# A change to a kernel

A Trainium2 kernel in Tile for eight cores. Each change is traced through the code before it is run; then its result is given, and at the end why.

## The reference

~~~python
import numpy as np
import jax
import jax.numpy as jnp
def _softmax(x, axis=-1):
    return jax.nn.softmax(x, axis=axis)
def _gelu(x):
    return jax.nn.gelu(x, approximate=True)
def _silu(x):
    return jax.nn.silu(x)
def _sigmoid(x):
    return jax.nn.sigmoid(x)
def _layernorm(x, axis=-1, eps=1e-05):
    m = jnp.mean(x, axis=axis, keepdims=True)
    v = jnp.var(x, axis=axis, keepdims=True)
    return (x - m) / jnp.sqrt(v + eps)
def _scatter_add(tgt, idx, src, axis=0):
    return tgt.at[idx].add(src)
def _segment_sum(src, seg, n):
    return jax.ops.segment_sum(src, seg, n)
kernel_name = 'mk_macaron_d1_jaxref_r4_6ec191'
def setup_float32(seed: int=0):
    np.random.seed(seed)
    _w = jnp.asarray
    def _L0_attn_setup():
        import jax, jax.numpy as jnp
        import numpy as np
        import math
        D_MODEL = 256
        NUM_HEADS = 16
        HEAD_DIM = D_MODEL // NUM_HEADS
        key = jax.random.key(0)
        k_x, k_qkv, k_o = jax.random.split(key, 3)
        B, S = (2, 512)
        x = jax.random.normal(k_x, (B, S, D_MODEL), dtype=jnp.float32)
        sigma_qkv = math.sqrt(2.0 / (D_MODEL + 3 * D_MODEL))
        w_qkv = jax.random.truncated_normal(k_qkv, -3.0, 3.0, (3 * D_MODEL, D_MODEL), dtype=jnp.float32) * sigma_qkv
        sigma_o = math.sqrt(2.0 / (D_MODEL + D_MODEL))
        w_out = jax.random.truncated_normal(k_o, -3.0, 3.0, (D_MODEL, D_MODEL), dtype=jnp.float32) * sigma_o
        return {'x': x, 'w_qkv': w_qkv, 'w_out': w_out}
    _L0_attn_in = _L0_attn_setup()
    def _L0_ffn_setup():
        import jax, jax.numpy as jnp
        import numpy as np
        K = 2
        key = jax.random.key(0)
        ks = jax.random.split(key, 9)
        B, S, D, O, E = (4, 256, 256, 256, 8)
        sc = 0.02
        return {'x': jax.random.normal(ks[0], (B, S, D), dtype=jnp.float32), 'gate_w': jax.random.normal(ks[1], (D, E), dtype=jnp.float32) * sc, 'gate_b': jax.random.normal(ks[2], (E,), dtype=jnp.float32) * sc, 'w1': jax.random.normal(ks[3], (E, D, O), dtype=jnp.float32) * sc, 'b1': jax.random.normal(ks[4], (E, O), dtype=jnp.float32) * sc, 'w2': jax.random.normal(ks[5], (E, O, O), dtype=jnp.float32) * sc, 'b2': jax.random.normal(ks[6], (E, O), dtype=jnp.float32) * sc, 'w3': jax.random.normal(ks[7], (E, O, O), dtype=jnp.float32) * sc, 'b3': jax.random.normal(ks[8], (E, O), dtype=jnp.float32) * sc}
    _L0_ffn_in = _L0_ffn_setup()
    _d = {'L0_attn_x': _L0_attn_in['x'], 'L0_attn_w_qkv': _L0_attn_in['w_qkv'], 'L0_attn_w_out': _L0_attn_in['w_out'], 'L0_ffn_gate_w': _L0_ffn_in['gate_w'], 'L0_ffn_gate_b': _L0_ffn_in['gate_b'], 'L0_ffn_w1': _L0_ffn_in['w1'], 'L0_ffn_b1': _L0_ffn_in['b1'], 'L0_ffn_w2': _L0_ffn_in['w2'], 'L0_ffn_b2': _L0_ffn_in['b2'], 'L0_ffn_w3': _L0_ffn_in['w3'], 'L0_ffn_b3': _L0_ffn_in['b3']}
    _x0 = _d['L0_attn_x']
    _d['L0_attn_x'] = jax.random.normal(jax.random.fold_in(jax.random.key(0), 1), (1, 4096, 256), dtype=_x0.dtype)
    del _x0
    return _d
def reference_float32(L0_attn_x, L0_attn_w_qkv, L0_attn_w_out, L0_ffn_gate_w, L0_ffn_gate_b, L0_ffn_w1, L0_ffn_b1, L0_ffn_w2, L0_ffn_b2, L0_ffn_w3, L0_ffn_b3):
    def _L0_attn_ref(x, w_qkv, w_out):
        import jax, jax.numpy as jnp
        import numpy as np
        import math
        D_MODEL = 256
        NUM_HEADS = 16
        HEAD_DIM = D_MODEL // NUM_HEADS
        B, S, _ = x.shape
        qkv = jnp.einsum('bsi,oi->bso', x, w_qkv)
        q, k, v = jnp.split(qkv, 3, axis=-1)
        def to_heads(t):
            return t.reshape(B, S, NUM_HEADS, HEAD_DIM).transpose(0, 2, 1, 3)
        q, k, v = (to_heads(q), to_heads(k), to_heads(v))
        scale = 1.0 / math.sqrt(HEAD_DIM)
        logits = jnp.einsum('bhsd,bhtd->bhst', q, k) * scale
        mask = jnp.tril(jnp.ones((S, S), dtype=bool))
        neg_inf = jnp.finfo(jnp.float32).min
        logits = jnp.where(mask, logits, neg_inf)
        probs = jax.nn.softmax(logits, axis=-1)
        probs = probs * mask.astype(probs.dtype)
        out = jnp.einsum('bhst,bhtd->bhsd', probs, v)
        out = out.transpose(0, 2, 1, 3).reshape(B, S, D_MODEL)
        return jnp.einsum('bsi,oi->bso', out, w_out)
    def _L0_ffn_ref(x, gate_w, gate_b, w1, b1, w2, b2, w3, b3):
        import jax, jax.numpy as jnp
        import numpy as np
        K = 2
        E = gate_w.shape[-1]
        logits = jnp.einsum('bsd,de->bse', x, gate_w) + gate_b
        probs = jax.nn.softmax(logits, axis=1)
        vals, idx = jax.lax.top_k(probs, K)
        h = jax.nn.relu(jnp.einsum('bsd,edo->ebso', x, w1) + b1[:, None, None, :])
        h = jax.nn.relu(jnp.einsum('ebso,eop->ebsp', h, w2) + b2[:, None, None, :])
        y = jax.nn.relu(jnp.einsum('ebso,eop->ebsp', h, w3) + b3[:, None, None, :])
        onehot = jax.nn.one_hot(idx, E, dtype=x.dtype)
        w_tok = jnp.einsum('bske,bsk->bse', onehot, vals)
        ind = onehot.max(axis=2)
        v = jnp.einsum('ebso,bse->eo', y, w_tok)
        out = jnp.einsum('bse,eo->bso', ind, v)
        return out
    x = L0_attn_x
    x = x + 0.5 * _L0_ffn_ref(_layernorm(x, axis=-1), L0_ffn_gate_w, L0_ffn_gate_b, L0_ffn_w1, L0_ffn_b1, L0_ffn_w2, L0_ffn_b2, L0_ffn_w3, L0_ffn_b3)
    x = x + _L0_attn_ref(_layernorm(x, axis=-1), L0_attn_w_qkv, L0_attn_w_out)
    x = x + 0.5 * _L0_ffn_ref(_layernorm(x, axis=-1), L0_ffn_gate_w, L0_ffn_gate_b, L0_ffn_w1, L0_ffn_b1, L0_ffn_w2, L0_ffn_b2, L0_ffn_w3, L0_ffn_b3)
    return x
_drawn_inputs = setup_float32
def setup_float32(seed=0):
    import zlib
    import numpy as np
    out = dict(_drawn_inputs(seed))
    spreads = {}
    factors = {'L0_ffn_gate_w': 8.0,
     'L0_ffn_gate_b': 8.0,
     'L0_ffn_w1': 8.0,
     'L0_ffn_b1': 8.0,
     'L0_ffn_w2': 8.0,
     'L0_ffn_b2': 8.0,
     'L0_ffn_w3': 8.0,
     'L0_ffn_b3': 8.0}
    for name, (base, spread) in spreads.items():
        noise = np.random.default_rng([zlib.crc32(name.encode()), seed]).standard_normal(out[name].shape)
        drawn = base * np.exp(spread * noise) if base else spread * noise
        out[name] = jnp.asarray(drawn.astype(out[name].dtype))
    for name, factor in factors.items():
        out[name] = (out[name] * factor).astype(out[name].dtype)
    return out
def setup_inputs():
    return {k: jnp.asarray(v).astype(jnp.bfloat16) for k, v in setup_float32(0).items()}
def reference(**inputs):
    out = reference_float32(**{k: v.astype(jnp.float32) for k, v in inputs.items()})
    return jax.tree.map(lambda v: v.astype(jnp.bfloat16), out)
~~~

## The kernel

This version passes the check below. Parts that the changes do not touch are left out, as marked.

~~~python
from contextlib import ExitStack
from concourse import mybir
import concourse.bass as bass
BF = mybir.dt.bfloat16
F = mybir.dt.float32
U32 = mybir.dt.uint32
ACT = mybir.ActivationFunctionType
ALU = mybir.AluOpType
AX = mybir.AxisListType
ENG = mybir.EngineType
G = [list(range(8))]
EPS = 1e-5
THR = 3.5
MS = {ENG.PE, ENG.Activation, ENG.DVE}
def input_shard_spec():
    return {}
def kernel(tc, ins, outs):
    nc = tc.nc
    out = outs[0]
    ins = {n: t[tuple([slice(None)] * len(t.shape))] for n, t in ins.items()}
    x = ins["L0_attn_x"]
    wq, wo = ins["L0_attn_w_qkv"], ins["L0_attn_w_out"]
    def exchange(*items):
        with tc.collective(replica_groups=G, shared_outs=[d for d, _, _, _ in items], sems=len(items)) as cc:
            incs = [cc.remote_dma_broadcast_einops(d, s, remote_sem=sem, **{mode: pat}) for (d, s, mode, pat), sem in zip(items, cc.sems)]
            for (d, _, _, _), sem, inc in zip(items, cc.sems, incs):
                cc.wait_inc(sem, inc, acquire=[d])
    with tc.sbuf_pool(name="const", bufs=1) as cp, tc.sbuf_pool(name="work", bufs=2) as wp:
        PS = {}
        def open_psum(**sizes):
            PS["stack"] = ExitStack()
            for n, k in sizes.items():
                PS[n] = PS["stack"].enter_context(tc.psum_pool(name="ps" + n, bufs=k, reuse_waits="tile"))
        def close_psum():
            PS.pop("stack").close()
        open_psum(L=3, O=1, M=1)
        def L(shape, dt=F):
            return PS["L"].tile(shape, dt, name="lg", tag="lg")
        def M(shape, dt=F):
            return PS["M"].tile(shape, dt, name="mm", tag="mm")
        cache = {}
        def C(shape, dt, name):
            if name not in cache:
                cache[name] = cp.tile(shape, dt, name=name)
            return cache[name]
        pid = nc.scalar.partition_id()
        xb = cp.tile([128, 4, 256], BF, name="xb")
        xv = x[0].rearrange("(c r p) d -> p r c d", r=8, p=128)
        nc.scalar.dma_start(out=xb[:], in_=xv[:, bass.ds(pid, 1), :, :].rearrange("p r c d -> p (r c) d"))
        w = cp.tile([128, 8, 3, 2, 256], BF, name="w")
        bnat = cp.tile([128, 3, 256], BF, name="bnat")
        nc.vector.memset(bnat[:].bitcast(U32), 0)
        gwb = cp.tile([128, 2, 8], BF, name="gwb")
        b3bc = cp.tile([128, 8, 256], BF, name="b3bc")
        gbb = cp.tile([8, 1], BF, name="gbb")
        for i in range(3):
            nc.sync.dma_start(out=bnat[:8, i, :], in_=ins["L0_ffn_b%d" % (i + 1)])
        wqn = cp.tile([128, 6, 256], BF, name="wqn")
        won = cp.tile([128, 2, 256], BF, name="won")
# ... lines 60 to 71 left out
        identf = cp.tile([128, 128], F, name="identf")
        nc.gpsimd.memset(identf[:], 0.0)
        nc.gpsimd.affine_select(out=identf[:], in_=identf[:], pattern=[[-1, 128]], compare_op=ALU.not_equal, fill=1.0, base=0, channel_multiplier=1)
        ident = cp.tile([128, 128], BF, name="ident")
        mhalf = cp.tile([128, 4], F, name="mhalf")
        epst = cp.tile([128, 1], F, name="epst")
        ones = cp.tile([128, 128], BF, name="ones")
        zeros = cp.tile([128, 384], BF, name="zeros")
        ones8f = cp.tile([8, 128], F, name="ones8f")
# ... lines 81 to 86 left out
        blk = cp.tile([128, 128], BF, name="blk")
# ... lines 88 to 91 left out
        oneh = cp.tile([128, 8, 128], BF, name="oneh")
        nc.gpsimd.tensor_copy(out=oneh[:], in_=identf[:, :8].unsqueeze(2).to_broadcast([128, 8, 128]))
        cap = cp.tile([128, 128], BF, name="cap")
        nc.gpsimd.memset(cap[:], 3.0e38)
        nc.gpsimd.affine_select(out=cap[:], in_=cap[:], pattern=[[1, 128]], compare_op=ALU.is_ge, fill=0.0, base=0, channel_multiplier=-1)
        gbf = cp.tile([8, 1], F, name="gbf")
        bT = cp.tile([128, 3, 2, 8], F, name="bT")
        x1 = cp.tile([128, 4, 256], F, name="x1")
        x2 = cp.tile([128, 4, 256], F, name="x2")
        x2b = cp.tile([128, 4, 256], BF, name="x2b")
        hTb = cp.tile([128, 2, 512], BF, name="hTb")
        hTl = cp.tile([128, 2, 512], BF, name="hTl")
        y = cp.tile([128, 4, 8, 256], BF, name="y")
        lt = cp.tile([128, 4, 8], F, name="lt")
        lT = cp.tile([8, 512], F, name="lT")
        x2all = cp.tile([128, 4, 8, 256], BF, name="x2all")
        wqT = cp.tile([128, 2, 2, 2, 128], BF, name="wqT")
        wvT = cp.tile([128, 2, 256], BF, name="wvT")
        woT = cp.tile([128, 2, 256], BF, name="woT")
        QK, V = [], []
        for c in range(4):
            QK.append(cp.tile([128, 2, 8, 128], BF, name="QK%d" % c))
            V.append(cp.tile([128, 8, 48], BF, name="V%d" % c))
# ... lines 115 to 117 left out
        Os = [cp.tile([128, 8, 32], BF, name="Os%d" % c) for c in range(4)]
        at = [cp.tile([128, 8, 32], BF, name="at%d" % c) for c in range(4)]
        stat1 = cp.tile([8, 1, 2], F, name="stat1")
        stat2 = cp.tile([8, 4, 2], F, name="stat2")
        safe = cp.tile([1, 1], mybir.dt.int32, name="safe")
        h32 = cp.tile([128, 4, 256], F, name="h32")
        for t in (C([128, 4, 128], BF, "indT1"), C([128, 256], BF, "vh1"), C([128, 256], BF, "vh2"), C([128, 4, 8, 128], BF, "iall")):
            nc.gpsimd.memset(t[:].bitcast(U32), 0)
        def act_copy(o, i):
            nc.scalar.activation(out=o, in_=i, func=ACT.Copy)
        def dve_copy(o, i):
            nc.vector.tensor_copy(out=o, in_=i)
        def warm(k, n="M"):
            p = M([128, 384]) if n == "M" else PS[n].tile([128, 384], F, name="ov")
            for _ in range(k):
                nc.tensor.matmul(p[:], lhsT=zeros[:, :128], rhs=zeros[:], start=True, stop=True)
        def ln_mv(srcs):
            n = len(srcs)
            st = wp.tile([128, 4, 6], F, name="st", bufs=4)
            mv = wp.tile([128, 4, 2], F, name="mv", bufs=4)
            for t in range(n):
                nc.vector.bn_stats(out=st[:, t, :], in_=srcs[t])
            for t in range(n):
                nc.vector.bn_aggr(out=mv[:, t, :], in_=st[:, t, :])
            return mv
        def ln_rs(mv, n, on_pool):
            rs = wp.tile([128, 4], F, name="rs", bufs=4)
            if on_pool:
                nc.gpsimd.tensor_scalar(out=rs[:, :n], in0=mv[:, :n, 1], scalar1=EPS, scalar2=None, op0=ALU.add)
                nc.gpsimd.tensor_tensor(out=rs[:, :n], in0=rs[:, :n], in1=mhalf[:, :n], op=ALU.pow)
            else:
                lv = wp.tile([128, 4], F, name="lv", bufs=4)
                nc.scalar.activation(out=lv[:, :n], in_=mv[:, :n, 1], func=ACT.Ln, bias=epst[:])
                nc.scalar.activation(out=rs[:, :n], in_=lv[:, :n], func=ACT.Exp, scale=-0.5)
            return rs
        def ln_apply(dst, src, mv, rs, t):
            nc.vector.tensor_scalar(out=dst, in0=src, scalar1=mv[:, t, 0:1], scalar2=rs[:, t : t + 1], op0=ALU.subtract, op1=ALU.mult)
        def mlp(t0, nt, split):
# ... lines 156 to 158 left out
            def l12(e, layer):
                fused = split and nt == 1 and layer == 1 and e >= 6
                def mm(p, half=None):
                    src = hTb[:, :, c0 : c0 + n] if layer == 0 else hs[e, 0][:]
                    if half is not None:
# ... lines 164 to 168 left out
                    for m in range(2):
                        if fused:
                            nc.tensor.matmul(p[:, m * n : (m + 1) * n], lhsT=bnat[:, layer, m * 128 : (m + 1) * 128], rhs=oneh[:, e, :n], start=True, stop=False)
                        for k in range(2):
                            nc.tensor.matmul(p[:, m * n : (m + 1) * n], lhsT=w[:, e, layer, k, m * 128 : (m + 1) * 128], rhs=src[:, k, :], start=k == 0 and not fused, stop=k == 1)
                def ev(p):
                    h = wp.tile([128, 2, n], BF, name="h%d" % layer, tag="h%d_%d" % (layer, n), bufs=3)
                    if fused:
                        nc.scalar.activation(out=h[:].rearrange("p m t -> p (m t)"), in_=p[:, : 2 * n], func=ACT.Relu)
                    for m in range(0 if fused else 2):
                        bias = bT[:, layer, m, e : e + 1]
                        src = p[:, m * n : (m + 1) * n]
                        if split and not (layer == 1 and e in dve2):
                            nc.scalar.activation(out=h[:, m, :], in_=src, func=ACT.Relu, bias=bias)
                        else:
                            nc.vector.tensor_scalar(out=h[:, m, :], in0=src, scalar1=bias, scalar2=0.0, op0=ALU.add, op1=ALU.max)
                    hs[e, layer] = h
                return layer, e, mm, ev
            def l3(e, ts):
                def mm(p):
                    h = hs[e, 1]
                    for t in ts:
                        for k in range(2):
                            nc.tensor.matmul(p[:, (t - ts[0]) * 256 : (t - ts[0] + 1) * 256], lhsT=h[:, k, t * 128 : (t + 1) * 128], rhs=w[:, e, 2, k, :], start=k == 0, stop=k == 1)
                def ev(p):
                    for t in ts[::2]:
                        tt = min(2, nt - t)
                        nc.vector.scalar_tensor_tensor(out=y[:, t0 + t : t0 + t + tt, e, :], in0=p[:, (t - ts[0]) * 256 : (t - ts[0] + tt) * 256].rearrange("p (t o) -> p t o", t=tt), scalar=-1.0, in1=b3bc[:, e, :].unsqueeze(1).to_broadcast([128, tt, 256]), op0=ALU.mult, op1=ALU.min)
                return 2 if ts[-1] == nt - 1 else 3, e, mm, ev
            steps = []
            for s in range(10):
                if s < 8:
                    steps.append(l12(s, 0))
                if 1 <= s < 9:
                    steps.append(l12(s - 1, 1))
                if s == 9 and nt == 4:
                    steps += [l3(7, (0, 1)), l3(7, (2, 3))]
                elif s >= 2:
                    steps.append(l3(s - 2, range(nt)))
            return steps
        def run_mlp(steps, ps, cols):
            for layer, e, mm, ev in steps:
                p = ps([128, cols])
                mm(p)
                ev(p)
                yield layer, e
        def tr_mm(p, hsrc):
            for k in range(2):
                nc.tensor.transpose(p[:, k, :], hsrc[:, k * 128 : (k + 1) * 128], identf[:])
        def tr_lo(p, c):
            sl = slice(c * 128, (c + 1) * 128)
            nc.vector.tensor_tensor(out=hTl[:, :, sl], in0=p, in1=hTb[:, :, sl], op=ALU.subtract)
        def tr_hl(ps, hsrc, c, act):
            p = ps([128, 2, 128])[:]
            tr_mm(p, hsrc)
            (act_copy if act else dve_copy)(hTb[:, :, c * 128 : (c + 1) * 128], p)
            tr_lo(p, c)
        def gate1(ps, c0, n):
            p = ps([128, 512])
            i = 0
            for hh in (hTb, hTl):
                for k in range(2):
                    nc.tensor.matmul(p[:8, :n], lhsT=gwb[:, k, :], rhs=hh[:, k, c0 : c0 + n], start=i == 0, stop=i == 3)
                    i += 1
            nc.vector.tensor_scalar(out=lT[:, c0 : c0 + n], in0=p[:8, :n], scalar1=gbf[:], scalar2=None, op0=ALU.add)
        def gate2(ps, t0, nt):
            p = ps([128, 4, 8])
            for t in range(nt):
                nc.tensor.transpose(p[:, t, :], lT[:, (t0 + t) * 128 : (t0 + t + 1) * 128], identf[:8, :8])
            dve_copy(lt[:, t0 : t0 + nt, :], p[:, :nt, :])
        def stats(stat, c0, n):
            nm = wp.tile([8, 1], F, name="nm")
            ex = wp.tile([8, 512], F, name="ex", bufs=1)
            nc.vector.reduce_max(out=stat[:, 0:1], in_=lT[:, c0 : c0 + n], axis=AX.X)
            nc.vector.tensor_scalar(out=nm[:], in0=stat[:, 0:1], scalar1=-1.0, scalar2=None, op0=ALU.mult)
            nc.scalar.activation(out=ex[:, :n], in_=lT[:, c0 : c0 + n], func=ACT.Exp, bias=nm[:], accum_out=stat[:, 1:2])
        def send_stats(stat, ns, which):
            allst = C([8, 8, 2 * ns], F, "allst%d" % which)
            exchange((allst[:], stat[:].rearrange("p c f -> p (c f)"), "repeat", "R p f -> S p R f"))
            return allst
        def route(ps, which, allst, ns, box):
            av = allst[:].rearrange("p r (c f) -> p (r c) f", f=2)
            mz = wp.tile([8, 2], F, name="mz")
            nmg = wp.tile([8, 1], F, name="nmg")
            ew = wp.tile([8, 8 * ns], F, name="ew")
            nc.vector.reduce_max(out=mz[:, 0:1], in_=av[:, :, 0], axis=AX.X)
            nc.vector.tensor_scalar(out=nmg[:], in0=mz[:, 0:1], scalar1=-1.0, scalar2=None, op0=ALU.mult)
            nc.scalar.activation(out=ew[:], in_=av[:, :, 0], func=ACT.Exp, bias=nmg[:])
            dgm = wp.tile([8, 8], F, name="dgm")
            nc.vector.tensor_scalar(out=dgm[:], in0=identf[:8, :8], scalar1=mz[:, 0:1], scalar2=None, op0=ALU.mult)
            yield
            es = wp.tile([8, 8 * ns], F, name="es")
            zs = wp.tile([8, 1], F, name="zs")
            nc.vector.scalar_tensor_tensor(out=es[:], in0=ew[:], scalar=1.0, in1=av[:, :, 1], op0=ALU.mult, op1=ALU.mult, accum_out=zs[:])
            nc.scalar.activation(out=mz[:, 1:2], in_=zs[:], func=ACT.Ln)
            yield
            dg = wp.tile([8, 8], F, name="dg")
            nc.vector.scalar_tensor_tensor(out=dg[:], in0=identf[:8, :8], scalar=mz[:, 1:2], in1=dgm[:], op0=ALU.mult, op1=ALU.add)
            yield
            if which == 2:
                yield
            p = ps([128, 8])
            nc.tensor.matmul(p[:], lhsT=ones8f[:], rhs=dg[:], start=True, stop=True)
            a = wp.tile([128, 4, 8], F, name="a")
            nc.vector.tensor_tensor(out=a[:], in0=lt[:], in1=p[:].unsqueeze(1).to_broadcast([128, 4, 8]), op=ALU.subtract)
            pr = wp.tile([128, 4, 8], F, name="pr")
            nc.scalar.activation(out=pr[:], in_=a[:], func=ACT.Exp)
            t8 = wp.tile([128, 4, 8], F, name="t8")
            for t in range(4):
                nc.vector.max(out=t8[:, t, :], in_=a[:, t, :])
            ind = wp.tile([128, 4, 8], F, name="ind")
            nc.vector.tensor_tensor(out=ind[:], in0=a[:], in1=t8[:, :, 1:2].to_broadcast([128, 4, 8]), op=ALU.is_ge)
            indr = wp.tile([128, 4, 2, 8], BF, name="indr", bufs=1)
            nc.vector.tensor_scalar(out=indr[:], in0=ind[:].unsqueeze(2).to_broadcast([128, 4, 2, 8]), scalar1=0.5, scalar2=None, op0=ALU.mult)
            yield
            wt = wp.tile([128, 4, 8], F, name="wt")
            nc.vector.scalar_tensor_tensor(out=wt[:], in0=pr[:], scalar=-1.0, in1=ind[:], op0=ALU.mult, op1=ALU.mult)
            whl = wp.tile([128, 4, 8, 2], BF, name="whl", bufs=1)
            nc.vector.tensor_copy(out=whl[:, :, :, 0], in_=wt[:])
            nc.vector.tensor_tensor(out=whl[:, :, :, 1], in0=wt[:], in1=whl[:, :, :, 0], op=ALU.subtract)
            yield
            yield
            box["whl"] = whl
            p = ps([128, 8, 2])
            for t in range(4):
                nc.tensor.matmul(p[:].rearrange("p a b -> p (a b)"), lhsT=ones[:], rhs=whl[:, t].rearrange("p a b -> p (a b)"), start=t == 0, stop=t == 3)
            wsb = wp.tile([128, 8], F, name="wsb")
            nc.vector.tensor_reduce(out=wsb[:], in_=p[:], axis=AX.X, op=ALU.add)
            corr = wp.tile([128, 2, 8], F, name="corr")
            nc.vector.tensor_tensor(out=corr[:], in0=bT[:, 2], in1=wsb[:].unsqueeze(1).to_broadcast([128, 2, 8]), op=ALU.mult)
            box["corr"] = corr
            yield
            indT = C([128, 4, 128], BF, "indT%d" % which)
            p = ps([128, 4, 128], BF)
            for t in range(4):
                nc.tensor.transpose(p[:16, t, :], indr[:, t, :, :].rearrange("p a b -> p (a b)"), ident[:])
            act_copy(indT[:16], p[:16])
            box["indT"] = indT
            if which == 2:
                iall = C([128, 4, 8, 128], BF, "iall")
                exchange((iall[:16], indT[:16], "repeat", "R p c i -> S p c R i"))
            yield
        def vzero():
            p = PS["O"].tile([128, 2, 8, 12], F, name="ov")
            nc.tensor.matmul(p[:].rearrange("p a b c -> p (a b c)"), lhsT=zeros[:, :128], rhs=zeros[:, :192], start=True, stop=False, skip_group_check=True)
            return p
        def vacc(p, whl, e):
            for t in range(4):
                for m in range(2):
                    nc.tensor.matmul(p[:, m, e, 0:2], lhsT=y[:, t, e, m * 128 : (m + 1) * 128], rhs=whl[:, t, e, :], start=False, stop=t == 3, skip_group_check=True)
        def vgather(p, corr, which):
            vr = wp.tile([128, 2, 8], F, name="vr")
            nc.vector.tensor_reduce(out=vr[:], in_=p[:, :, :, 0:2], axis=AX.X, op=ALU.add)
            vs = C([128, 2, 8], F, "vs%d" % which)
            nc.vector.tensor_tensor(out=vs[:], in0=vr[:], in1=corr[:], op=ALU.subtract)
            vall = C([128, 2, 8, 8], F, "vall%d" % which)
            exchange((vall[:], vs[:], "repeat", "R p m e -> S p m R e"))
            return vall
        def vsplit(ps, vall, which):
            vsum = wp.tile([128, 2, 8], F, name="vsum")
            hl = wp.tile([128, 2, 2, 8], BF, name="hl")
            nc.vector.tensor_reduce(out=vsum[:], in_=vall[:].rearrange("p m r e -> p m e r"), axis=AX.X, op=ALU.add)
            nc.vector.tensor_copy(out=hl[:, :, 0, :], in_=vsum[:])
            nc.vector.tensor_tensor(out=hl[:, :, 1, :], in0=vsum[:], in1=hl[:, :, 0, :], op=ALU.subtract)
            vh = C([128, 256], BF, "vh%d" % which)
            for m in range(2):
                p = ps[m]([128, 128], BF)
                nc.tensor.transpose(p[:16], hl[:, m].rearrange("p h e -> p (h e)"), ident[:])
                (act_copy, dve_copy)[m](vh[:16, m * 128 : (m + 1) * 128], p[:16])
            return vh
        def ffn_rest(g, which, allst, ns, box, psr, vp, gap, stride, last=()):
            r = route(psr, which, allst, ns, box)
            ready, done, n = [], 0, 0
            for layer, e in g:
                n += 1
                if layer == 2:
                    ready.append(e)
                if n > gap and (n - gap) % stride == 0 and (which == 1 or "corr" not in box):
                    next(r, 0)
                if "whl" in box and done < len(ready) - 1:
                    vacc(vp, box["whl"], done)
                    done += 1
            while "corr" not in box:
                next(r)
            if which == 1:
                next(r, 0)
            for f in last:
                f()
            while done < 8:
                vacc(vp, box["whl"], done)
                done += 1
            return r
        def wq_tr(k, ps):
            p = ps([128, 6, 128], BF)
            for m in range(6):
                nc.tensor.transpose(p[:, m, :], wqn[:, m, k * 128 : (k + 1) * 128], ident[:])
            sv = p[:, 0:4, :].rearrange("p (j m) (s h d) -> p j m s h d", j=2, h=2, d=16)
            for hh in range(2):
                for j in range(2):
                    act_copy(wqT[:, k, hh, j, :].rearrange("p (m s d) -> p m s d", m=2, d=16), sv[:, j, :, :, hh])
            act_copy(wvT[:, k, :].rearrange("p (m i) -> p m i", m=2), p[:, 4:6, :])
        def wo_tr(ps):
            p = ps([128, 2, 2, 128], BF)
            for k in range(2):
                for m in range(2):
                    nc.tensor.transpose(p[:, k, m, :], won[:, m, k * 128 : (k + 1) * 128], ident[:])
            act_copy(woT[:].rearrange("p k (m i) -> p k m i", m=2), p[:])
        def wo_later():
            wo_tr(M)
            yield
        gr = C([128, 2, 4, 128], BF, "gr")
        fr = C([128, 4], F, "fr")
        def bound():
            p = M([128, 4, 128])
            for i in range(4):
                for k in range(2):
                    nc.tensor.matmul(p[:, i, :], lhsT=wqT[:, k, i // 2, i % 2, :], rhs=wqT[:, k, i // 2, i % 2, :], start=k == 0, stop=k == 1)
            nc.vector.tensor_tensor(out=gr[:, 0], in0=p[:], in1=blk[:].unsqueeze(1).to_broadcast([128, 4, 128]), op=ALU.mult)
            yield
            p = M([128, 4, 128])
            for i in range(4):
                nc.tensor.matmul(p[:, i, :], lhsT=gr[:, 0, i, :], rhs=gr[:, 0, i, :], start=True, stop=True)
            dve_copy(gr[:, 1], p[:])
            yield
            p = M([128, 4, 128])
            for i in range(4):
                nc.tensor.matmul(p[:, i, :], lhsT=gr[:, 1, i, :], rhs=gr[:, 1, i, :], start=True, stop=True)
            g4 = wp.tile([128, 4, 128], F, name="g4", bufs=1)
            gc = wp.tile([128, 4, 128], F, name="gc", bufs=1)
            dve_copy(gc[:], p[:])
            yield
            nc.gpsimd.tensor_tensor(out=g4[:], in0=gc[:], in1=gc[:], op=ALU.mult)
            yield "free"
            nc.vector.reduce_sum(out=fr[:], in_=g4[:], axis=AX.X)
            frb = C([128, 4], BF, "frb")
            dve_copy(frb[:], fr[:])
            yield "free"
            p = M([128, 4])
            nc.tensor.matmul(p[:], lhsT=blk[:], rhs=frb[:], start=True, stop=True)
            fs = wp.tile([128, 2, 2], F, name="fs", bufs=1)
            dve_copy(fs[:].rearrange("p a b -> p (a b)"), p[:])
            ok = wp.tile([128, 2], F, name="ok", bufs=1)
            nc.vector.tensor_tensor(out=ok[:], in0=fs[:, :, 0], in1=fs[:, :, 1], op=ALU.mult)
            okb = wp.tile([128, 2], BF, name="okb", bufs=1)
            nc.vector.tensor_scalar(out=okb[:], in0=ok[:], scalar1=THR, scalar2=None, op0=ALU.is_le)
            oks = C([128, 1], BF, "oks")
            nc.vector.tensor_tensor(out=oks[:], in0=okb[:, 0:1], in1=okb[:, 1:2], op=ALU.mult)
            yield
            p = M([1, 1])
            nc.tensor.matmul(p[:], lhsT=oks[:], rhs=ones[:, 0:1], start=True, stop=True)
            dve_copy(safe[:], p[:])
            yield
        def qkv(px, c, ps, pre):
# ... lines 422 to 424 left out
            hb = wp.tile([128, 256], BF, name="hb", bufs=4)
            ln_apply(hb[:], px[c], mv, rs, 0)
            yield
            p = (ps if pre else M)([128, 2, 128], BF)
            for k in range(2):
                nc.tensor.transpose(p[:, k, :], hb[:, k * 128 : (k + 1) * 128], ident[:])
            hT = wp.tile([128, 2, 128], BF, name="hT")
            (act_copy if pre else dve_copy)(hT[:], p[:])
            yield
            if pre:
# ... lines 435 to 447 left out
            p = PS["O"].tile([128, 256], F, name="ov") if pre else M([128, 256])
# ... lines 449 to 454 left out
        def qk(u, Ps):
            j, T = u
            off = max(0, T - 4 * j)
            lg = L([128, 2, 512])
            wd = 512 - off * 128
            for hh in range(2):
                b = 64 * hh
                nc.tensor.matmul(lg[:, hh, :wd], lhsT=QK[T // 8][b : b + 64, 1, T % 8, :], rhs=QK[j // 2][b : b + 64, 0, 4 * (j % 2) + off : 4 * (j % 2) + 4, :], start=True, stop=True)
            P = wp.tile([128, 2, 512], BF, name="P", bufs=7)
            nc.scalar.activation(out=P[:, :, :wd], in_=lg[:, :, :wd], func=ACT.Exp, scale=0.25)
            Ps[u] = P
        def mask(u, Ps):
            j, T = u
            if T >= 4 * j:
                P = Ps[u]
                nc.vector.tensor_tensor(out=P[:, :, :128], in0=P[:, :, :128], in1=cap[:].unsqueeze(1).to_broadcast([128, 2, 128]), op=ALU.min)
        def pv(u, Ps, ovs, last, first):
            j, T = u
            off = max(0, T - 4 * j)
            if first:
                ovs[j] = PS["O"].tile([128, 4, 2, 48], F, name="ov")
                nc.tensor.matmul(ovs[j][:].rearrange("p a b c -> p (a b c)"), lhsT=zeros[:, :128], rhs=zeros[:], start=True, stop=False, skip_group_check=True)
            P = Ps.pop(u)
# ... lines 478 to 480 left out
            if last:
                r = wp.tile([128, 4, 2], F, name="r")
# ... lines 483 to 527 left out
        def send_out(c):
            exchange((at[c][:], Os[c][:], "rearrange", "R p S f -> S p R f"))
        def piece(c, ps, fast):
            p = ps([128, 2, 128], BF)
            av = at[c][:].rearrange("p r f -> p (r f)")
            for k in range(2):
                nc.tensor.transpose(p[:, k, :], av[:, k * 128 : (k + 1) * 128], ident[:])
            atT = wp.tile([128, 2, 128], BF, name="atT")
            dve_copy(atT[:], p[:])
            yield
            p = ps([128, 256])
            for k in range(2):
                nc.tensor.matmul(p[:], lhsT=atT[:, k, :], rhs=woT[:, k, :], start=k == 0, stop=k == 1)
            nc.vector.tensor_tensor(out=x2[:, c, :], in0=p[:], in1=x1[:, c, :], op=ALU.add)
            mv = ln_mv([x2[:, c, :]])
            rs = ln_rs(mv, 1, not fast)
            nc.gpsimd.tensor_copy(out=x2b[:, c, :], in_=x2[:, c, :])
            exchange((x2all[:, c], x2b[:, c, :], "repeat", "R p f -> S p R f"))
            yield
            if not fast:
                yield "free"
                yield "free"
            h3 = wp.tile([128, 256], F, name="h3")
            ln_apply(h3[:], x2[:, c, :], mv, rs, 0)
            yield "free"
            tr_hl(ps, h3, c, fast)
            yield "solo"
            gate1(ps, c * 128, 128)
            yield
            stats(stat2[:, c], c * 128, 128)
            gate2(ps, c, 1)
            yield
        light, heavy, later = [], [], {}
        def background(slot, full, wide, early):
            if slot and (background.was_heavy or early or not full):
                return
            before, background.was_heavy = background.was_heavy, False
            while light:
# ... lines 566 to 571 left out
                light.pop(0)
            while heavy and not heavy[0]:
                heavy.pop(0)
            if heavy:
                background.was_heavy = True
                p = M([128, 512])
                two = [heavy[0].pop(0) for _ in range(min(2 if wide and not slot else 1, len(heavy[0])))]
                for i, (_, _, mm, _) in enumerate(two):
                    mm(p[:, 256 * i : 256 * i + 256])
                for i, (_, _, _, ev) in enumerate(two):
                    ev(p[:, 256 * i : 256 * i + 256])
            elif full and not before and not slot:
                warm(2)
        background.was_heavy = False
        def pause(k):
            for _ in range(k):
                yield "free"
        def spaced(steps, k):
            for tag in steps:
                yield tag or "solo"
                yield from pause(k)
        def then_experts(c):
            heavy.append(mlp(c, 1, False))
            if c in later:
                light.append(later.pop(c))
            yield "free"
        def finished(j):
            c = j // 2
            if j % 2 == 1:
                send_out(c)
                if c < 3:
                    light.extend([pause(3), piece(c, M, False), then_experts(c)])
        def rest():
            attend(range(8), background, finished)
            while light or any(heavy):
                background(0, True, True, False)
            close_psum()
            open_psum(L=6, O=1, M=1)
            warm(2)
            g = run_mlp(mlp(3, 1, True), L, 256)
            for i, _ in enumerate(piece(3, L, True)):
                if i < 3:
                    warm((2, 9, 1)[i])
                elif i == 3 or i == 4:
                    next(g)
            allst = send_stats(stat2, 4, 2)
            vp = vzero()
            box2 = {}
            r2 = ffn_rest(g, 2, allst, 4, box2, L, vp, 6, 2)
            iall = C([128, 4, 8, 128], BF, "iall")
            vall = vgather(vp, box2["corr"], 2)
            for _ in r2:
                pass
            close_psum()
            open_psum(F=7, V=1)
            def T():
                return PS["F"].tile([128, 2, 256], F, name="fin", tag="fin")
            def added(i):
                p = T()
                nc.tensor.matmul(p[:].rearrange("p j d -> p (j d)"), lhsT=ident[:], rhs=x2all[:, i // 4, 2 * (i % 4) : 2 * (i % 4) + 2, :].rearrange("p j d -> p (j d)"), start=True, stop=False, skip_group_check=True)
                return p
            pre = {i: added(i) for i in (0, 2, 4, 6)}
            dummy = PS["V"].tile([128, 384], F, name="mv", tag="mv")
            for _ in range(1):
                nc.tensor.matmul(dummy[:], lhsT=zeros[:, :128], rhs=zeros[:], start=True, stop=True)
            vh = vsplit((lambda sh, dt: PS["V"].tile(sh, dt, name="mv", tag="mv"), lambda sh, dt: PS["F"].tile(sh, dt, name="fin", tag="fin")), vall, 2)
            ovw = out[0].rearrange("(c r p) d -> p c r d", r=8, p=128)
            for i in range(16):
                c, r = i // 4, 2 * (i % 4)
                p = T() if i % 2 else pre.pop(i)
                for j in range(2):
                    nc.tensor.matmul(p[:, j, :], lhsT=iall[:, c, r + j, :], rhs=vh[:], start=i % 2 == 1, stop=True, skip_group_check=True)
                paired = i >= 4
                if not (paired and i % 2):
                    ot = wp.tile([128, 4, 256], BF, name="ot", bufs=8)
                half = 2 * (paired and i % 2)
                if i % 2:
                    nc.vector.tensor_tensor(out=ot[:, half : half + 2, :], in0=p[:], in1=x2all[:, c, r : r + 2, :], op=ALU.add)
                else:
                    act_copy(ot[:, 0:2, :], p[:])
                if not paired:
                    nc.sync.dma_start(out=ovw[:, c, r : r + 2, :], in_=ot[:, 0:2, :])
                elif i % 2:
                    nc.sync.dma_start(out=ovw[:, c, r - 2 : r + 2, :], in_=ot[:])
                if i % 2 and i + 7 < 16:
                    pre[i + 7] = added(i + 7)
            close_psum()
        def row_max():
            neg = wp.tile([128, 2, 32], BF, name="neg", bufs=1)
            for T in range(32):
                mx = wp.tile([128, 2, 8], F, name="mx")
                for gidx in range(T // 4 + 1):
# ... lines 664 to 669 left out
                    if gidx == T // 4:
                        sc = wp.tile([128, 2, 512], F, name="sc", bufs=1)
                        act_copy(sc[:, :, :wd], src)
                        nc.gpsimd.affine_select(out=sc[:, :, wd - 128 : wd], in_=sc[:, :, wd - 128 : wd], pattern=[[0, 2], [-1, 128]], compare_op=ALU.is_ge, fill=-3.0e38, base=0, channel_multiplier=1)
                        src = sc[:, :, :wd]
                    nc.vector.reduce_max(out=mx[:, :, gidx], in_=src, axis=AX.X)
                m1 = wp.tile([128, 2], F, name="m1")
                nc.vector.reduce_max(out=m1[:], in_=mx[:, :, : T // 4 + 1], axis=AX.X)
                nc.vector.tensor_scalar(out=neg[:, :, T], in0=m1[:], scalar1=-1.0, scalar2=None, op0=ALU.mult)
            for hh in range(2):
                p = M([128, 128], BF)
                nc.tensor.transpose(p[:32, :], neg[:, hh, :], ident[:])
                nt = wp.tile([32, 128], BF, name="nt")
                dve_copy(nt[:], p[:32, :])
                for c in range(4):
                    nc.sync.dma_start(out=QK[c][64 * hh + 16 : 64 * hh + 17, 0, :, :], in_=nt[8 * c : 8 * c + 8, :])
        nc.scalar.preload_act_table_set("natural_log_exp_and_others")
        box1 = {}
        with tc.manual_schedule(engines=MS):
            warm(15, "O")
# ... lines 690 to 692 left out
            for t in range(5):
# ... lines 694 to 696 left out
                if t > 0:
                    ln_apply(h32[:, t - 1, :], xb[:, t - 1, :], mvs[t - 1][0], mvs[t - 1][1], 0)
                    pt.append((L if t < 3 else M)([128, 2, 128])[:] if t < 4 else PS["O"].tile([128, 2, 128], F, name="ov")[:])
                    tr_mm(pt[t - 1], h32[:, t - 1, :])
                    act_copy(hTb[:, :, (t - 1) * 128 : t * 128], pt[t - 1])
                if t == 3:
                    p0 = L([128, 1024])
# ... lines 704 to 706 left out
                tr_lo(pt[t], t)
            p = L([128, 3, 2, 8], BF)
            for i in range(3):
                for m in range(2):
                    nc.tensor.transpose(p[:, i, m, :], bnat[:8, i, m * 128 : (m + 1) * 128], ident[:8, :8])
            act_copy(bT[:], p[:])
            ev0(p0)
            dve_copy(gbf[:], gbb[:])
            g = run_mlp(steps, L, 1024)
            gate1(M, 0, 512)
            next(g)
            gate2(M, 0, 4)
            stats(stat1[:, 0], 0, 512)
            allst = send_stats(stat1, 1, 1)
            vp = vzero()
            ffn_rest(g, 1, allst, 1, box1, M, vp, 3, 2, last=(lambda: wq_tr(0, L), lambda: wq_tr(1, L)))
            vall = vgather(vp, box1["corr"], 1)
            pa, pb, pc = L([128, 2, 512]), L([128, 2, 512]), L([128, 2, 512])
            px = [pa[:, 0, 0:256], pb[:, 0, 0:256], pb[:, 1, 0:256], pc[:, 0, 0:256]]
            for c in range(4):
                nc.tensor.matmul(px[c], lhsT=ident[:], rhs=xb[:, c, :], start=True, stop=False, skip_group_check=True)
            def warm_pc(k):
                for _ in range(k):
                    nc.tensor.matmul(pc[:, 1, :384], lhsT=zeros[:, :128], rhs=zeros[:], start=True, stop=True)
            warm(3)
            box1["vh"] = vsplit((M, lambda sh, dt: PS["O"].tile(sh, dt, name="ov")), vall, 1)
            warm_pc(2)
            for c in range(4):
                nc.tensor.matmul(px[c], lhsT=box1["indT"][:, c, :], rhs=box1["vh"][:], start=False, stop=True, skip_group_check=True)
            warm(6)
            srcs = [px[0]] + [x1[:, c, :] for c in range(1, 4)]
            q = [qkv(srcs, c, L, c < 1) for c in range(4)]
            next(q[0])
            act_copy(x1[:, 1:3, :], pb[:, :, 0:256])
            act_copy(x1[:, 3, :], px[3])
            next(q[0])
            next(q[0])
# ... lines 744 to 746 left out
            next(q[0])
            act_copy(x1[:, 0, :], px[0])
            next(q[1])
            next(q[2])
            next(q[1])
            def others():
                for i in (1, 1, 2, 3, 2, 2, 3, 2, 3, 3, 3):
                    next(q[i])
                    yield
# ... lines 756 to 758 left out
        safe_r = nc.values_load(safe[0:1, 0:1], min_val=0, max_val=128)
        with tc.If(safe_r < 128):
            open_psum(L=3, O=1, M=1)
            row_max()
            rest()
~~~

## The check

Each version is built for the chip and then run in the instruction-level simulator with its race detector on. The run must end, and the outputs must be finite and agree with the reference within bounds. A version can fail by a data race, a semaphore race, a deadlock, NaN or inf, wrong values, a read of memory that it has not written, or a refusal by the build. The simulator fills memory that was never written with NaN and refuses most reads of bytes that still belong to an earlier tile. Tile gives a tile its slot at its first write; tiles of one tag take their slots in the order in which the code first writes them, while other ready work may be reordered; a deadlock over slots is found when the kernel is built.

## Change 1, to the kernel above

~~~diff
--- before.py
+++ after.py
@@ -260,13 +260,13 @@
             es = wp.tile([8, 8 * ns], F, name="es")
             zs = wp.tile([8, 1], F, name="zs")
             nc.vector.scalar_tensor_tensor(out=es[:], in0=ew[:], scalar=1.0, in1=av[:, :, 1], op0=ALU.mult, op1=ALU.mult, accum_out=zs[:])
+            if which == 2:
+                yield
             nc.scalar.activation(out=mz[:, 1:2], in_=zs[:], func=ACT.Ln)
             yield
             dg = wp.tile([8, 8], F, name="dg")
             nc.vector.scalar_tensor_tensor(out=dg[:], in0=identf[:8, :8], scalar=mz[:, 1:2], in1=dgm[:], op0=ALU.mult, op1=ALU.add)
             yield
-            if which == 2:
-                yield
             p = ps([128, 8])
             nc.tensor.matmul(p[:], lhsT=ones8f[:], rhs=dg[:], start=True, stop=True)
             a = wp.tile([128, 4, 8], F, name="a")
@@ -276,19 +276,31 @@
             t8 = wp.tile([128, 4, 8], F, name="t8")
             for t in range(4):
                 nc.vector.max(out=t8[:, t, :], in_=a[:, t, :])
-            ind = wp.tile([128, 4, 8], F, name="ind")
+            ind = wp.tile([128, 4, 8], BF, name="ind", bufs=1)
             nc.vector.tensor_tensor(out=ind[:], in0=a[:], in1=t8[:, :, 1:2].to_broadcast([128, 4, 8]), op=ALU.is_ge)
-            indr = wp.tile([128, 4, 2, 8], BF, name="indr", bufs=1)
-            nc.vector.tensor_scalar(out=indr[:], in0=ind[:].unsqueeze(2).to_broadcast([128, 4, 2, 8]), scalar1=0.5, scalar2=None, op0=ALU.mult)
-            yield
+            yield
+            def indicator():
+                indT = C([128, 4, 128], BF, "indT%d" % which)
+                p = ps([128, 4, 128], BF)
+                for t in range(4):
+                    nc.tensor.transpose(p[:8, t, :], ind[:, t, :], ident[:])
+                act_copy(indT[:8], p[:8])
+                box["indT"] = indT
+                if which == 2:
+                    iall = C([128, 4, 8, 128], BF, "iall")
+                    exchange((iall[:8], indT[:8], "repeat", "R p c i -> S p c R i"))
             wt = wp.tile([128, 4, 8], F, name="wt")
             nc.vector.scalar_tensor_tensor(out=wt[:], in0=pr[:], scalar=-1.0, in1=ind[:], op0=ALU.mult, op1=ALU.mult)
             whl = wp.tile([128, 4, 8, 2], BF, name="whl", bufs=1)
             nc.vector.tensor_copy(out=whl[:, :, :, 0], in_=wt[:])
             nc.vector.tensor_tensor(out=whl[:, :, :, 1], in0=wt[:], in1=whl[:, :, :, 0], op=ALU.subtract)
             yield
-            yield
+            if which == 1:
+                yield
             box["whl"] = whl
+            if which == 2:
+                indicator()
+                yield
             p = ps([128, 8, 2])
             for t in range(4):
                 nc.tensor.matmul(p[:].rearrange("p a b -> p (a b)"), lhsT=ones[:], rhs=whl[:, t].rearrange("p a b -> p (a b)"), start=t == 0, stop=t == 3)
@@ -298,16 +310,9 @@
             nc.vector.tensor_tensor(out=corr[:], in0=bT[:, 2], in1=wsb[:].unsqueeze(1).to_broadcast([128, 2, 8]), op=ALU.mult)
             box["corr"] = corr
             yield
-            indT = C([128, 4, 128], BF, "indT%d" % which)
-            p = ps([128, 4, 128], BF)
-            for t in range(4):
-                nc.tensor.transpose(p[:16, t, :], indr[:, t, :, :].rearrange("p a b -> p (a b)"), ident[:])
-            act_copy(indT[:16], p[:16])
-            box["indT"] = indT
-            if which == 2:
-                iall = C([128, 4, 8, 128], BF, "iall")
-                exchange((iall[:16], indT[:16], "repeat", "R p c i -> S p c R i"))
-            yield
+            if which == 1:
+                indicator()
+                yield
         def vzero():
             p = PS["O"].tile([128, 2, 8, 12], F, name="ov")
             nc.tensor.matmul(p[:].rearrange("p a b c -> p (a b c)"), lhsT=zeros[:, :128], rhs=zeros[:, :192], start=True, stop=False, skip_group_check=True)
@@ -325,25 +330,23 @@
             exchange((vall[:], vs[:], "repeat", "R p m e -> S p m R e"))
             return vall
         def vsplit(ps, vall, which):
-            vsum = wp.tile([128, 2, 8], F, name="vsum")
-            hl = wp.tile([128, 2, 2, 8], BF, name="hl")
-            nc.vector.tensor_reduce(out=vsum[:], in_=vall[:].rearrange("p m r e -> p m e r"), axis=AX.X, op=ALU.add)
-            nc.vector.tensor_copy(out=hl[:, :, 0, :], in_=vsum[:])
-            nc.vector.tensor_tensor(out=hl[:, :, 1, :], in0=vsum[:], in1=hl[:, :, 0, :], op=ALU.subtract)
+            vsum = wp.tile([128, 2, 8], BF, name="vsum")
+            with nc.allow_low_precision("sums are taken in fp32 and rounded once"):
+                nc.vector.tensor_reduce(out=vsum[:], in_=vall[:].rearrange("p m r e -> p m e r"), axis=AX.X, op=ALU.add)
             vh = C([128, 256], BF, "vh%d" % which)
             for m in range(2):
                 p = ps[m]([128, 128], BF)
-                nc.tensor.transpose(p[:16], hl[:, m].rearrange("p h e -> p (h e)"), ident[:])
-                (act_copy, dve_copy)[m](vh[:16, m * 128 : (m + 1) * 128], p[:16])
+                nc.tensor.transpose(p[:8], vsum[:, m], ident[:])
+                (act_copy, dve_copy)[m](vh[:8, m * 128 : (m + 1) * 128], p[:8])
             return vh
-        def ffn_rest(g, which, allst, ns, box, psr, vp, gap, stride, last=()):
+        def ffn_rest(g, which, allst, ns, box, psr, vp, at, last=()):
             r = route(psr, which, allst, ns, box)
             ready, done, n = [], 0, 0
             for layer, e in g:
                 n += 1
                 if layer == 2:
                     ready.append(e)
-                if n > gap and (n - gap) % stride == 0 and (which == 1 or "corr" not in box):
+                if n in at and "indT" not in box or n in at and which == 2 and "corr" not in box:
                     next(r, 0)
                 if "whl" in box and done < len(ready) - 1:
                     vacc(vp, box["whl"], done)
@@ -617,11 +620,9 @@
             allst = send_stats(stat2, 4, 2)
             vp = vzero()
             box2 = {}
-            r2 = ffn_rest(g, 2, allst, 4, box2, L, vp, 6, 2)
+            ffn_rest(g, 2, allst, 4, box2, L, vp, (6, 8, 9, 11, 13, 15, 17, 19))
             iall = C([128, 4, 8, 128], BF, "iall")
             vall = vgather(vp, box2["corr"], 2)
-            for _ in r2:
-                pass
             close_psum()
             open_psum(F=7, V=1)
             def T():
@@ -719,7 +720,7 @@
             stats(stat1[:, 0], 0, 512)
             allst = send_stats(stat1, 1, 1)
             vp = vzero()
-            ffn_rest(g, 1, allst, 1, box1, M, vp, 3, 2, last=(lambda: wq_tr(0, L), lambda: wq_tr(1, L)))
+            ffn_rest(g, 1, allst, 1, box1, M, vp, range(5, 40, 2), last=(lambda: wq_tr(0, L), lambda: wq_tr(1, L)))
             vall = vgather(vp, box1["corr"], 1)
             pa, pb, pc = L([128, 2, 512]), L([128, 2, 512]), L([128, 2, 512])
             px = [pa[:, 0, 0:256], pb[:, 0, 0:256], pb[:, 1, 0:256], pc[:, 0, 0:256]]
~~~

### Trace

1. Hunks in order.
 - Hunk 1, `route`: for `which == 2` the extra `yield` moves from before the `ps([128, 8])` matmul to before the `Ln`.
 - Hunk 2, `route`: `ind` becomes BF with `bufs=1`. `indr` ([128, 4, 2, 8], scaled by 0.5) is deleted. A nested `indicator()` transposes `ind` into `p[:8]`, copies to `indT[:8]`, and for `which == 2` exchanges `iall[:8]`. One yield before `box["whl"]` stays only for `which == 1`.
 - Hunk 3: the old 16-row transpose block goes; `indicator()` runs after `corr` for `which == 1` only.
 - Hunk 4, `vsplit`: the high/low pair `hl` is replaced by one BF `vsum`, and `vh[:8]` is written instead of `vh[:16]`.
 - Hunk 5, `ffn_rest`: `gap, stride` become a container `at`, with a new stepping condition.
 - Hunks 6 and 7: the call sites pass `(6, 8, 9, 11, 13, 15, 17, 19)` and `range(5, 40, 2)`, and the drain of `r2` is removed.

2. Moved `yield`. Could `mz[:, 1:2]` be read before `Ln` writes it? For `which == 2` the resumptions are: 1 ends after `dgm`, 2 after `es` and `zs`, 3 after `Ln`, 4 after `dg`, 5 after `ind`, 6 after `whl`, 7 after `indicator()`, 8 after `corr`. `dg` comes in resumption 4, after `Ln` in 3. It closes there.

3. Trip counts, second FFN. With `nt = 1`, `mlp` builds 8 + 8 + 8 = 24 steps. `piece(3, L, True)` yields at i = 0 to 5, and `next(g)` is called at i = 3 and 4, so `ffn_rest` sees n = 1 to 22. The eight members of `at` give exactly eight resumptions, the last at n = 19, which sets `box["corr"]`. At resumption 7 (n = 17) `indT` enters the box, but the second half of the condition, `n in at and which == 2 and "corr" not in box`, still holds at 19. The generator is left suspended at its yield after `corr`. What follows that yield is `if which == 1:`, so the removed `for _ in r2` loses no instruction.

4. Trip counts, first FFN. With `nt = 4`, there are 8 + 8 + 7 + 2 = 25 steps; one `next(g)` is spent, leaving n = 1 to 24. `at` hits 5, 7, ..., 23. Resumptions for `which == 1`: 1 `dgm`, 2 `es` and `Ln`, 3 `dg`, 4 `ind`, 5 `whl` data, 6 empty, 7 `box["whl"]` and `corr`, 8 `indicator()`. The eighth is at n = 19, and then `"indT" not in box` is false and the second half needs `which == 2`. The later `next(r, 0)` only finishes the generator. `box1["indT"]` is therefore set before its use with `box1["vh"]`.

5. Is every operand legal? `nc.tensor.transpose(p[:8, t, :], ind[:, t, :], ident[:])` takes [128, 8] BF and a BF identity into [8, 128] BF PSUM. The PSUM page of the Trainium skill says transposes write the input dtype, in pairs of 2-byte slots; a run of 128 elements is even, contiguous and starts at t * 256 bytes, so each element lands at its own address. The tile is 1024 bytes per partition, inside one 2 KiB bank. `transpose(p[:8], vsum[:, m], ident[:])` has the same form. `is_ge` gives 0 or 1, exact in BF. The BF `tensor_reduce` sits under `nc.allow_low_precision`. Nothing refuses these.

6. Unwritten rows? The matmuls in the final adds use all 128 partitions: `lhsT=iall[:, c, r + j, :]`, `rhs=vh[:]`, and in the first FFN `box1["indT"][:, c, :]`. Rows 8 to 127 now keep the initial `nc.gpsimd.memset(t[:].bitcast(U32), 0)` over `indT1`, `vh1`, `vh2` and `iall`. Rows 8 to 15 are zero in both factors, so they add zero. `indT2` is not in that memset, but only `indT[:8]` is written and only `indT[:8]` is sent. No NaN enters here.

7. Reuse of `ind` with `bufs=1`: readers are `wt` on DVE and the PE transposes in `indicator()`. In the first FFN the last reader is the eighth resumption; the next tile of the tag is written in the second FFN, much later in every queue. `indicator()` for `which == 2` allocates an `L` tile that `act_copy` reads straight away, with six slots, and the following `ps([128, 8, 2])` is read by the `wsb` reduce. Neither slot is held past its own resumption, so no slot cycle appears. The `iall` exchange now precedes the `vall` exchange on every core in the same order, and it still waits its own increment with `acquire=[d]`.

8. Scale. The reference adds `0.5 * _L0_ffn_ref(...)` twice. Where is the 0.5? Before the change, each token's row was `indr` = 0.5 * ind duplicated over `a = 2`, and `vh` held the high part in rows 0 to 7 and the low part in rows 8 to 15. The matmul gave 0.5 * hi + 0.5 * lo = 0.5 * v per selected expert. The duplication carried the precision pair, not a factor of two.

9. Now the product is `ind` (1.0) times `vsum` (v). Is the half put back elsewhere?
 - `wt` still has `scalar=-1.0`.
 - `whl` splits `wt` unscaled.
 - `corr` is `bT[:, 2]` times `wsb`, with lines unchanged.
 - `vs = vr - corr` is unchanged, and `vsum` is a plain add.
 - `act_copy` has no scale argument.
 - The final add is `ident` times `x2all` plus `iall` times `vh`, or the DVE `ALU.add`, both unscaled.

 The left-out lines are outside the diff, so they are what they were when 0.5 in `indr` gave the right answer. They cannot hold a new half.

10. Check of v itself. `y = min(-p, b3)` = b3 - relu(p + b3). Times -w it gives w * relu - w * b3; `corr` is -w * b3 summed, and subtracting it leaves the sum of w * relu. That is the full v, so the previous half was needed and the new output is exactly doubled, up to rounding.

11. Size of the error. With the factor 8, weights have a spread of 0.16; through 256 inputs, activations have a spread of a few units. The probabilities over the 4096 tokens of an expert sum to 1, with the larger ones mostly inside the top two, so v is of order one, and two experts add per token. The missing half is thus comparable to x itself, whose spread is 1. It enters `px` and `x1`, then the layernorm, then the second FFN doubles its own term as well. Values remain finite.

12. Other numerics: rounding v to BF once, rather than carrying a low part, costs about 2^-9 relative, which is small beside a BF output. That one is harmless.

13. Weighing. Stepping, slots, zero rows and operand rules closed in steps 2 to 7. The lost 0.5 holds on every schedule, on every token and in both FFN blocks, with nothing met earlier in the printed lines. The forecast is that the run ends with finite outputs that differ from the reference beyond the bounds.

Verdict before the run: it gives wrong values (chance of passing: 4 in 100).

### Result

The version gave wrong values.

~~~text
AssertionError: relative error 1.013711e+00 > 2e-2
assert 1.0137112776218897 < 0.02
~~~

## Trying a fix

Steps 8 to 10 found it: deleting `indr` lost the 0.5 of both FFN terms, hence the message's 1.0137 against 0.02. `wt` is the best place for it: both `vacc` and `corr` derive from `whl`, so one `scalar=-0.5` halves each.

~~~diff
--- before.py
+++ after.py
@@ -291,5 +291,5 @@
                     exchange((iall[:8], indT[:8], "repeat", "R p c i -> S p c R i"))
             wt = wp.tile([128, 4, 8], F, name="wt")
-            nc.vector.scalar_tensor_tensor(out=wt[:], in0=pr[:], scalar=-1.0, in1=ind[:], op0=ALU.mult, op1=ALU.mult)
+            nc.vector.scalar_tensor_tensor(out=wt[:], in0=pr[:], scalar=-0.5, in1=ind[:], op0=ALU.mult, op1=ALU.mult)
             whl = wp.tile([128, 4, 8, 2], BF, name="whl", bufs=1)
             nc.vector.tensor_copy(out=whl[:, :, :, 0], in_=wt[:])
~~~

Both terms of `vs` are linear in `whl`, and a factor of two is exact in BF, so each `vs` becomes half of v and the indicator rows stay 1.0. No tile, yield or wait changes. The risk left is `vsum` rounded once to BF: a shift of about 2^-9 in `x1` may flip near ties of the second top-2. The BF attention path already brings rounding of that order, so a pass is likely. Chance of passing: 85 in 100.

The patched version passed the check.

The run bears out the cause: one `scalar=-0.5` on `wt` halves `vr` and `corr` alike, and the outputs came within the bounds. It cures the fault in both FFN blocks, adds no order and gives up no part of the change. The single BF rounding of `vsum` is accepted on these inputs; other inputs with nearer ties in the top-2 were not tried. The patched version was not run on a chip.

## Why change 1 failed

The rule is that each FFN term must carry the reference's coefficient 0.5 exactly once on its way to the output; it comes from the reference and the code. Before the change, `scalar1=0.5` in `indr` protected these lines. The product of indicator and v is linear in both, so the half may sit in either factor; since `whl` feeds both parts of `vs`, it may also sit in `wt`.

A chip would be harmed too, since the arithmetic itself is wrong, though no chip run is shown.

The trace in hindsight. Steps 8 to 10 decided it. Step 1 miscounts the diff: "Hunk 5, `ffn_rest`" and "Hunks 6 and 7: the call sites" should read hunk 4, which also holds `vsplit`, and hunks 5 and 6; six are printed. Step 10's "the new output is exactly doubled" holds for the term that the first block adds to x, given its inputs, while v itself is unchanged; the kernel's output also holds x and attention, and the second block starts from other inputs. The 22 trips and the eight resumptions recount correctly. Step 4's 24 trips overlook `p0 = L([128, 1024])` and `ev0(p0)`, which evaluate a step outside `g`. The lines that take this step are left out, so 23 trips are likely but not shown; the eighth resumption falls at n = 19 either way. Step 11's "mostly inside the top two" and "of order one" were estimates; the message confirms a large error, not those figures. The patched version's pass settles, for the simulator, the doubts in steps 2 to 7 and 12, since it keeps the new yields, the zero rows, the earlier `iall` exchange and the single BF rounding.

To carry over. When a change deletes a tile that both rearranges data and multiplies by a constant, follow that constant through every remaining factor of the product to the output and compare it with the reference's coefficient.
